# A change to a kernel

A Trainium2 kernel in Tile for eight cores. Each change is traced through the code before it is run; then its result is given, and at the end why.

## The reference

~~~python
import numpy as np
import jax
import jax.numpy as jnp
def _softmax(x, axis=-1):
    return jax.nn.softmax(x, axis=axis)
def _gelu(x):
    return jax.nn.gelu(x, approximate=True)
def _silu(x):
    return jax.nn.silu(x)
def _sigmoid(x):
    return jax.nn.sigmoid(x)
def _layernorm(x, axis=-1, eps=1e-05):
    m = jnp.mean(x, axis=axis, keepdims=True)
    v = jnp.var(x, axis=axis, keepdims=True)
    return (x - m) / jnp.sqrt(v + eps)
def _scatter_add(tgt, idx, src, axis=0):
    return tgt.at[idx].add(src)
def _segment_sum(src, seg, n):
    return jax.ops.segment_sum(src, seg, n)
kernel_name = 'mk_prb_d1_jaxref_r4_48e697'
def setup_float32(seed: int=0):
    np.random.seed(seed)
    _w = jnp.asarray
    def _L0_attn_setup():
        import jax, jax.numpy as jnp
        import numpy as np
        B, N, D = (4, 1024, 256)
        H, F = (16, 128)
        HD = D // H
        key = jax.random.key(0)
        k1, k2, k3, k4, k5 = jax.random.split(key, 5)
        x = jax.random.normal(k1, (B, N, D), dtype=jnp.float32)
        W_qkv = jax.random.normal(k2, (3 * D, D), dtype=jnp.float32) * np.sqrt(2.0 / D)
        proj = jax.random.normal(k3, (H, HD, F), dtype=jnp.float32) / np.sqrt(HD)
        W_out = jax.random.normal(k4, (D, D), dtype=jnp.float32) * np.sqrt(2.0 / D)
        b_out = jnp.zeros((D,), dtype=jnp.float32)
        return {'x': x, 'W_qkv': W_qkv, 'proj': proj, 'W_out': W_out, 'b_out': b_out}
    _L0_attn_in = _L0_attn_setup()
    def _L0_ffn_setup():
        import jax, jax.numpy as jnp
        import numpy as np
        from jax import lax
        D = 256
        H = 1024
        E = 8
        TOPK = 2
        key = jax.random.key(0)
        ks = jax.random.split(key, 7)
        s = 0.02
        return {'x': jax.random.normal(ks[0], (2, 512, D), dtype=jnp.float32), 'W1': jax.random.normal(ks[1], (E, D, H), dtype=jnp.float32) * s, 'b1': jnp.zeros((E, H), dtype=jnp.float32), 'W2': jax.random.normal(ks[2], (E, H, D), dtype=jnp.float32) * s, 'b2': jnp.zeros((E, D), dtype=jnp.float32), 'Wr': jax.random.normal(ks[3], (D, E), dtype=jnp.float32) * s, 'br': jnp.zeros((E,), dtype=jnp.float32)}
    _L0_ffn_in = _L0_ffn_setup()
    _d = {'L0_attn_x': _L0_attn_in['x'], 'L0_attn_W_qkv': _L0_attn_in['W_qkv'], 'L0_attn_proj': _L0_attn_in['proj'], 'L0_attn_W_out': _L0_attn_in['W_out'], 'L0_attn_b_out': _L0_attn_in['b_out'], 'L0_ffn_W1': _L0_ffn_in['W1'], 'L0_ffn_b1': _L0_ffn_in['b1'], 'L0_ffn_W2': _L0_ffn_in['W2'], 'L0_ffn_b2': _L0_ffn_in['b2'], 'L0_ffn_Wr': _L0_ffn_in['Wr'], 'L0_ffn_br': _L0_ffn_in['br']}
    _x0 = _d['L0_attn_x']
    _d['L0_attn_x'] = jax.random.normal(jax.random.fold_in(jax.random.key(0), 1), (8, 512, 256), dtype=_x0.dtype)
    del _x0
    return _d
def reference_float32(L0_attn_x, L0_attn_W_qkv, L0_attn_proj, L0_attn_W_out, L0_attn_b_out, L0_ffn_W1, L0_ffn_b1, L0_ffn_W2, L0_ffn_b2, L0_ffn_Wr, L0_ffn_br):
    def _L0_attn_ref(x, W_qkv, proj, W_out, b_out):
        import jax, jax.numpy as jnp
        import numpy as np
        B, N, D = (4, 1024, 256)
        H, F = (16, 128)
        HD = D // H
        b, n, d = x.shape
        qkv = x @ W_qkv.T
        q, k, v = jnp.split(qkv, 3, axis=-1)
        reshp = lambda t: t.reshape(b, n, H, HD).transpose(0, 2, 1, 3)
        q, k, v = (reshp(q), reshp(k), reshp(v))
        q_p = jax.nn.elu(jnp.einsum('bhnd,hdf->bhnf', q, proj)) + 1.0
        k_p = jax.nn.elu(jnp.einsum('bhnd,hdf->bhnf', k, proj)) + 1.0
        kv = jnp.einsum('bhnf,bhnd->bhfd', k_p, v)
        attn = jnp.einsum('bhnf,bhfd->bhnd', q_p, kv)
        k_sum = k_p.sum(axis=2)
        z = 1.0 / (jnp.einsum('bhnf,bhf->bhn', q_p, k_sum) + 1e-08)
        attn = attn * z[..., None]
        attn = attn.transpose(0, 2, 1, 3).reshape(b, n, d)
        return attn @ W_out.T + b_out
    def _L0_ffn_ref(x, W1, b1, W2, b2, Wr, br):
        import jax, jax.numpy as jnp
        import numpy as np
        from jax import lax
        D = 256
        H = 1024
        E = 8
        TOPK = 2
        B, S, _ = x.shape
        xf = x.reshape(-1, D)
        logits = xf @ Wr + br
        topv, _ = lax.top_k(logits, TOPK)
        thresh = topv[:, TOPK - 1:TOPK]
        masked = jnp.where(logits >= thresh, logits, -jnp.inf)
        weights = jax.nn.softmax(masked, axis=-1)
        h = jax.nn.gelu(jnp.einsum('td,edh->eth', xf, W1) + b1[:, None, :], approximate=False)
        expert_out = jnp.einsum('eth,ehd->etd', h, W2) + b2[:, None, :]
        out = jnp.einsum('etd,te->td', expert_out, weights)
        return out.reshape(B, S, D)
    x = L0_attn_x
    xn = _layernorm(x, axis=-1)
    x = x + _L0_attn_ref(xn, L0_attn_W_qkv, L0_attn_proj, L0_attn_W_out, L0_attn_b_out) + _L0_ffn_ref(xn, L0_ffn_W1, L0_ffn_b1, L0_ffn_W2, L0_ffn_b2, L0_ffn_Wr, L0_ffn_br)
    return x
_drawn_inputs = setup_float32
def setup_float32(seed=0):
    import zlib
    import numpy as np
    out = dict(_drawn_inputs(seed))
    spreads = {'L0_attn_b_out': (0.0, 0.1),
     'L0_ffn_b1': (0.0, 0.319),
     'L0_ffn_b2': (0.0, 0.1),
     'L0_ffn_br': (0.0, 0.1)}
    factors = {'L0_attn_proj': 3.951}
    for name, (base, spread) in spreads.items():
        noise = np.random.default_rng([zlib.crc32(name.encode()), seed]).standard_normal(out[name].shape)
        drawn = base * np.exp(spread * noise) if base else spread * noise
        out[name] = jnp.asarray(drawn.astype(out[name].dtype))
    for name, factor in factors.items():
        out[name] = (out[name] * factor).astype(out[name].dtype)
    return out
def setup_inputs():
    return {k: jnp.asarray(v).astype(jnp.bfloat16) for k, v in setup_float32(0).items()}
def reference(**inputs):
    out = reference_float32(**{k: v.astype(jnp.float32) for k, v in inputs.items()})
    return jax.tree.map(lambda v: v.astype(jnp.bfloat16), out)
~~~

## The kernel

This version passes the check below. Lines that stand in the diff are not repeated here, as marked.

~~~python
import numpy as np
# ... lines 2 to 13 stand in the diff
    nc = tc.nc
    out = outs[0]
    x_d = ins["L0_attn_x"]
    wqkv_d, proj_d = ins["L0_attn_W_qkv"], ins["L0_attn_proj"]
    wout_d, bout_d = ins["L0_attn_W_out"], ins["L0_attn_b_out"]
# ... lines 19 to 196 stand in the diff
            an = wp.tile([128, 16, 16], BF16, name="an")
            nc.vector.tensor_tensor(out=an[:], in0=at[:, :, 0:16], in1=z[:].to_broadcast([128, 16, 16]), op=ALU.mult)
            tp = pmm.tile([128, 2, 128], BF16, name="tp", tag="mm")
            for c in range(2):
# ... lines 201 to 229 stand in the diff
            inc = cc.remote_dma_broadcast_einops(every[:], mine[:].rearrange("p i d -> p (i d)"), remote_sem=recv, repeat="R p f -> S p R f")
            cc.wait_inc(recv, inc, acquire=[every[:]])
        nc.sync.dma_start(out=out.rearrange("r (i p) d -> p r i d", p=128), in_=every[:].rearrange("p r (i d) -> p r i d", d=256))
~~~

## The check

Each version is built for the chip and then run in the instruction-level simulator with its race detector on. The run must end, and the outputs must be finite and agree with the reference within bounds. A version can fail by a data race, a semaphore race, a deadlock, NaN or inf, wrong values, a read of memory that it has not written, or a refusal by the build. The simulator fills memory that was never written with NaN and refuses most reads of bytes that still belong to an earlier tile. Tile gives a tile its slot at its first write; tiles of one tag take their slots in the order in which the code first writes them, while other ready work may be reordered; a deadlock over slots is found when the kernel is built.

## Change 1, to the kernel above

~~~diff
--- before.py
+++ after.py
@@ -2,12 +2,20 @@
 import ml_dtypes
 from concourse import mybir
 import concourse.bass as bass
+from concourse.bass_types import dram_disjoint_views
 F32 = mybir.dt.float32
 BF16 = mybir.dt.bfloat16
+F16 = mybir.dt.float16
+I32 = mybir.dt.int32
+U32 = mybir.dt.uint32
+ET = mybir.EngineType
 AF = mybir.ActivationFunctionType
 ALU = mybir.AluOpType
 AX = mybir.AxisListType
 ALLM = ("core_a", "core_b", "hbm")
+NB = 15
+NS = NB * 128
+ROW = 260
 def input_shard_spec():
     return {"L0_attn_x": (ALLM, None, None)}
 def kernel(tc, ins, outs):
@@ -19,178 +27,293 @@
     w1_d, b1_d = ins["L0_ffn_W1"], ins["L0_ffn_b1"]
     w2_d, b2_d = ins["L0_ffn_W2"], ins["L0_ffn_b2"]
     wr_d, br_d = ins["L0_ffn_Wr"], ins["L0_ffn_br"]
-    cst = np.zeros((128, 129), np.float32)
-    cst[:, 0:128] = np.eye(128)
+    cb = np.zeros((128, 128 + 128 + 272), np.float32)
+    cb[:, 0:128] = np.eye(128)
+    cb[:, 128:256] = np.triu(np.ones((128, 128)), 1)
+    bm = np.zeros((128, 4, 4, 17))
     for j in range(4):
-        cst[32 * j + 16, 128] = 1.0
-    cst_d = nc.inline_tensor(cst.astype(ml_dtypes.bfloat16))
-    onev_d = nc.inline_tensor(np.ascontiguousarray(cst[:, 128:129]))
+        bm[32 * j:32 * j + 16, :, j, :] = 1.0
+    cb[:, 256:528] = bm.reshape(128, 272)
+    cb_d = nc.inline_tensor(cb.astype(ml_dtypes.bfloat16))
+    it_d = nc.inline_tensor(np.broadcast_to(np.arange(512), (128, 512)).astype(np.float16))
+    cf = np.zeros((128, 7 * 8 + 8 + 8 + 8), np.float32)
+    cf[:, 0:56] = np.repeat(np.arange(7), 8)[None]
+    cf[:, 56:64] = np.repeat(np.arange(128)[:, None] + 128 * np.arange(4)[None], 2, axis=1)
+    cf[:, 64:72] = 128 * np.arange(8) + 1
+    cf[:, 72:80] = 896 - 128 * np.arange(8)
+    cf_d = nc.inline_tensor(cf)
     with tc.sbuf_pool(name="const", bufs=1) as cp, \
          tc.sbuf_pool(name="work", bufs=3) as wp, \
-         tc.psum_pool(name="big", bufs=2) as pbig, \
-         tc.psum_pool(name="mm", bufs=2) as pmm, \
+         tc.tile_pool(name="dram", bufs=1, space=bass.MemoryType.DRAM) as dp, \
+         tc.psum_pool(name="phi", bufs=3) as pphi, \
+         tc.psum_pool(name="mm", bufs=3) as pmm, \
          tc.psum_pool(name="acc", bufs=1) as pacc:
         x_sb = cp.tile([128, 4, 256], BF16, name="x_sb")
         nc.sync.dma_start(out=x_sb[:], in_=x_d[0].rearrange("(i p) d -> p i d", p=128))
-        ident = cp.tile([128, 129], BF16, name="ident")
-        nc.scalar.dma_start(out=ident[:], in_=cst_d[:, :])
-        onev = cp.tile([128, 1], F32, name="onev")
-        nc.scalar.dma_start(out=onev[:], in_=onev_d[:, :])
-        idn = ident[:, 0:128]
+        cbs = cp.tile([128, 528], BF16, name="cbs")
+        nc.scalar.dma_start(out=cbs[:], in_=cb_d[:, :])
+        idn, triu, bmask = cbs[:, 0:128], cbs[:, 128:256], cbs[:, 256:528].rearrange("p (g f) -> p g f", g=4)
         wq_sb = cp.tile([128, 6, 256], BF16, name="wq_sb")
-        nc.sync.dma_start(out=wq_sb[:], in_=wqkv_d.rearrange("(r p) d -> p r d", p=128))
-        proj_sb = cp.tile([128, 4, 128], BF16, name="proj_sb")
-        nc.gpsimd.memset(proj_sb[:], 1.0)
+        wq_v = wqkv_d.rearrange("(r p) d -> p r d", p=128)
+        nc.sync.dma_start(out=wq_sb[:], in_=wq_v)
         wr_sb = cp.tile([128, 2, 8], BF16, name="wr_sb")
         nc.scalar.dma_start(out=wr_sb[:], in_=wr_d.rearrange("(c p) e -> p c e", p=128))
         br_sb = cp.tile([1, 8], BF16, name="br_sb")
         nc.scalar.dma_start(out=br_sb[:], in_=br_d[None, :])
+        cfs = cp.tile([128, 80], F32, name="cfs")
+        nc.scalar.dma_start(out=cfs[:], in_=cf_d[:, :])
+        proj_sb = cp.tile([128, 4, 128], BF16, name="proj_sb")
+        nc.vector.memset(proj_sb[:], 0.0)
         pj = proj_d.rearrange("(g j) d f -> j d g f", j=4)
         for j in range(4):
-            nc.scalar.dma_start(out=proj_sb[32 * j:32 * j + 16, :, :], in_=pj[j])
+            nc.sync.dma_start(out=proj_sb[32 * j:32 * j + 16, :, :], in_=pj[j])
+        b1_sb = cp.tile([64, 128], BF16, name="b1_sb")
+        nc.sync.dma_start(out=b1_sb[:], in_=b1_d.rearrange("e (m p) -> (e m) p", p=128))
+        iotat = cp.tile([128, 512], F16, name="iotat")
+        nc.sync.dma_start(out=iotat[:], in_=it_d[:, :])
         wo_sb = cp.tile([128, 2, 256], BF16, name="wo_sb")
         nc.sync.dma_start(out=wo_sb[:], in_=wout_d.rearrange("(r p) d -> p r d", p=128))
         bb_sb = cp.tile([9, 256], BF16, name="bb_sb")
-        nc.scalar.dma_start(out=bb_sb[0:8, :], in_=b2_d[:, :])
-        nc.scalar.dma_start(out=bb_sb[8:9, :], in_=bout_d[None, :])
-        b1_sb = cp.tile([64, 128], BF16, name="b1_sb")
-        nc.scalar.dma_start(out=b1_sb[:], in_=b1_d.rearrange("e (m p) -> (e m) p", p=128))
+        nc.sync.dma_start(out=bb_sb[0:8, :], in_=b2_d[:, :])
+        nc.sync.dma_start(out=bb_sb[8:9, :], in_=bout_d[None, :])
         w1_sb = cp.tile([128, 8, 2, 1024], BF16, name="w1_sb")
         w2_sb = cp.tile([128, 8, 8, 256], BF16, name="w2_sb")
         for e in range(8):
             nc.sync.dma_start(out=w1_sb[:, e], in_=w1_d[e].rearrange("(c p) h -> p c h", p=128))
+        for e in range(8):
             nc.sync.dma_start(out=w2_sb[:, e], in_=w2_d[e].rearrange("(m p) d -> p m d", p=128))
-        ones_row = cp.tile([1, 128], BF16, name="ones_row")
-        nc.vector.memset(ones_row[:], 1.0)
+        xg_t = dp.tile([NS, ROW], BF16, name="xg_d")
+        xg_d = xg_t[:, :]
+        views = dram_disjoint_views(xg_d, 8)
+        zero = cp.tile([128, ROW], BF16, name="zero")
+        nc.gpsimd.memset(zero[:], 0.0)
+        nc.gpsimd.dma_start(out=xg_d.rearrange("(b p) r -> p b r", p=128), in_=zero[:].rearrange("p (o r) -> p o r", o=1).to_broadcast([128, NB, ROW]))
+        mhalf = cp.tile([128, 4, 1], F32, name="mhalf")
+        nc.gpsimd.memset(mhalf[:], -0.5)
         wt = cp.tile([128, 2, 2, 16, 32], BF16, name="wt")
         nc.gpsimd.memset(wt[:], 0.0)
         vext = cp.tile([128, 4, 16, 17], BF16, name="vext")
         nc.gpsimd.memset(vext[:], 1.0)
+        kn = cp.tile([128, 4, 16, 32], BF16, name="kn")
+        nc.gpsimd.memset(kn[:], 0.0)
+        onesq = cp.tile([128, 128], BF16, name="onesq")
+        nc.vector.memset(onesq[:], 1.0)
         wcat = cp.tile([128, 4, 9], BF16, name="wcat")
         nc.vector.memset(wcat[:], 1.0)
+        z3 = cp.tile([128, 3, 16], F32, name="z3")
+        nc.vector.memset(z3[:], 0.0)
+        cum = cp.tile([128, 5, 8], BF16, name="cum")
+        nc.vector.memset(cum[:, 0, :], 0.0)
         mv = cp.tile([128, 4, 2], F32, name="mv")
         for i in range(4):
             st = wp.tile([128, 6], F32, name="st")
             nc.vector.bn_stats(out=st[:], in_=x_sb[:, i, :])
             nc.vector.bn_aggr(out=mv[:, i, :], in_=st[:])
-        eps = cp.tile([128, 1], F32, name="eps")
-        nc.vector.memset(eps[:], 1e-5)
         rstd = cp.tile([128, 4, 1], F32, name="rstd")
-        nc.scalar.activation(rstd[:], mv[:, :, 1:2], AF.Sqrt, bias=eps[:])
-        nc.vector.reciprocal(rstd[:], rstd[:])
-        xn = cp.tile([128, 4, 256], BF16, name="xn")
-        for i in range(4):
-            nc.vector.tensor_scalar(out=xn[:, i, :], in0=x_sb[:, i, :], scalar1=mv[:, i, 0:1],
+        nc.vector.tensor_scalar(out=rstd[:], in0=mv[:, :, 1:2], scalar1=1e-5, scalar2=None, op0=ALU.add)
+        nc.gpsimd.tensor_tensor(out=rstd[:], in0=rstd[:], in1=mhalf[:], op=ALU.pow)
+        pay = cp.tile([128, 4, 2, ROW], BF16, name="pay")
+        xn = [pay[:, i, 0, 0:256] for i in range(4)]
+        for i in range(4):
+            nc.vector.tensor_scalar(out=xn[i], in0=x_sb[:, i, :], scalar1=mv[:, i, 0:1],
                                     scalar2=rstd[:, i, :], op0=ALU.subtract, op1=ALU.mult)
+        for i in range(4):
+            nc.gpsimd.tensor_copy(pay[:, i, 1, 0:256], xn[i])
+        nc.gpsimd.tensor_copy(pay[:, :, :, 256:258].bitcast(F32), cfs[:, 56:64].rearrange("p (i c o) -> p i c o", i=4, o=1))
         xnT = cp.tile([128, 2, 512], BF16, name="xnT")
         tp = pmm.tile([128, 2, 512], BF16, name="tp", tag="mm")
-        for c in range(2):
-            for i in range(4):
-                nc.tensor.transpose(out=tp[:, c, i * 128:(i + 1) * 128], in_=xn[:, i, c * 128:(c + 1) * 128], identity=idn)
+        for i in range(4):
+            for c in range(2):
+                nc.tensor.transpose(out=tp[:, c, i * 128:(i + 1) * 128], in_=xn[i][:, c * 128:(c + 1) * 128], identity=idn)
         nc.vector.tensor_copy(xnT[:], tp[:])
-        for qk in range(2):
+        with tc.high_priority():
+            lg = pmm.tile([128, 4, 8], F32, name="lg", tag="mm")
+            for i in range(4):
+                for c in range(2):
+                    nc.tensor.matmul(lg[:, i, :], lhsT=xnT[:, c, i * 128:(i + 1) * 128], rhs=wr_sb[:, c, :], start=(c == 0), stop=False)
+                nc.tensor.matmul(lg[:, i, :], lhsT=onesq[0:1, :], rhs=br_sb[:], start=False, stop=True)
+            lgs = cp.tile([128, 4, 8], F32, name="lgs")
+            nc.vector.tensor_copy(lgs[:], lg[:])
+            mx = cp.tile([128, 4, 8], F32, name="mx")
+            for i in range(4):
+                nc.vector.max(out=mx[:, i, :], in_=lgs[:, i, :])
+            mask = cp.tile([128, 4, 8], BF16, name="mask")
+            nc.vector.tensor_tensor(out=mask[:], in0=lgs[:], in1=mx[:, :, 1:2].to_broadcast([128, 4, 8]), op=ALU.is_ge)
+            ew = cp.tile([128, 4, 8], F32, name="ew")
+            nc.vector.tensor_tensor(out=ew[:], in0=lgs[:], in1=mx[:, :, 0:1].to_broadcast([128, 4, 8]), op=ALU.subtract)
+            nc.scalar.activation(ew[:], ew[:], AF.Exp)
+            for i in range(4):
+                nc.vector.tensor_tensor(out=cum[:, i + 1, :], in0=cum[:, i, :], in1=mask[:, i, :], op=ALU.add)
+            pp = pmm.tile([128, 5, 8], F32, name="pp", tag="mm")
+            nc.tensor.matmul(pp[:].rearrange("p i e -> p (i e)"), lhsT=onesq[:], rhs=cum[:].rearrange("p i e -> p (i e)"), start=True, stop=False, skip_group_check=True)
+            nc.tensor.matmul(pp[:, 0:4, :].rearrange("p i e -> p (i e)"), lhsT=triu, rhs=mask[:].rearrange("p i e -> p (i e)"), start=False, stop=True, skip_group_check=True)
+            pos = cp.tile([128, 5, 8], F32, name="pos")
+            nc.vector.tensor_copy(pos[:], pp[:])
+            cnt = pos[:, 4, :]
+            za, zb, zi = z3[:, 0], z3[:, 1], z3[:, 2]
+            nc.vector.tensor_scalar(out=za[:, 8:16], in0=cnt, scalar1=128.0, scalar2=None, op0=ALU.is_gt)
+            nc.vector.scalar_tensor_tensor(out=za[:, 8:16], in0=cnt, scalar=256.0, in1=za[:, 8:16], op0=ALU.is_gt, op1=ALU.add)
+            nc.vector.scalar_tensor_tensor(out=za[:, 8:16], in0=cnt, scalar=384.0, in1=za[:, 8:16], op0=ALU.is_gt, op1=ALU.add)
+            nc.vector.tensor_tensor(out=zb[:, 8:16], in0=za[:, 8:16], in1=za[:, 7:15], op=ALU.add)
+            nc.vector.tensor_tensor(out=za[:, 8:16], in0=zb[:, 8:16], in1=zb[:, 6:14], op=ALU.add)
+            nc.vector.tensor_tensor(out=zi[:, 8:16], in0=za[:, 8:16], in1=za[:, 4:12], op=ALU.add)
+            dl = cp.tile([128, 1, 8], F32, name="dl")
+            nc.vector.scalar_tensor_tensor(out=dl[:, 0, :], in0=zi[:, 7:15], scalar=128.0, in1=cfs[:, 72:80], op0=ALU.mult, op1=ALU.add)
+            sk = cp.tile([128, 4, 8], F32, name="sk")
+            nc.vector.scalar_tensor_tensor(out=sk[:], in0=pos[:, 0:4, :], scalar=128.0, in1=dl[:].to_broadcast([128, 4, 8]), op0=ALU.is_ge, op1=ALU.mult)
+            nc.vector.tensor_tensor(out=sk[:], in0=sk[:], in1=pos[:, 0:4, :], op=ALU.add)
+            nc.vector.tensor_tensor(out=sk[:], in0=sk[:], in1=cfs[:, 64:72].rearrange("p (o e) -> p o e", o=1).to_broadcast([128, 4, 8]), op=ALU.add)
+            nc.vector.tensor_tensor(out=sk[:], in0=sk[:], in1=mask[:], op=ALU.mult)
+            sl = cp.tile([128, 4, 8], F32, name="sl")
+            for i in range(4):
+                nc.vector.max(out=sl[:, i, :], in_=sk[:, i, :])
+            idx = cp.tile([128, 4, 2], U32, name="idx")
+            nc.vector.tensor_scalar(out=idx[:], in0=sl[:, :, 0:2], scalar1=-1.0, scalar2=None, op0=ALU.add)
+            nc.vector.tensor_tensor(out=ew[:], in0=ew[:], in1=mask[:], op=ALU.mult)
+            sm = cp.tile([128, 4, 1], F32, name="sm")
+            nc.vector.reduce_sum(out=sm[:], in_=ew[:], axis=AX.X)
+            nc.vector.reciprocal(sm[:], sm[:])
+            wgt = cp.tile([128, 4, 8], F32, name="wgt")
+            nc.vector.tensor_tensor(out=wgt[:], in0=ew[:], in1=sm[:].to_broadcast([128, 4, 8]), op=ALU.mult)
+            for c in range(2):
+                wc = wp.tile([128, 4, 8], F32, name="wc")
+                nc.vector.tensor_tensor(out=wc[:], in0=sk[:], in1=sl[:, :, c:c + 1].to_broadcast([128, 4, 8]), op=ALU.is_equal)
+                nc.vector.tensor_tensor(out=wc[:], in0=wc[:], in1=wgt[:], op=ALU.mult)
+                nc.vector.reduce_sum(out=pay[:, :, c, 258:260].bitcast(F32), in_=wc[:], axis=AX.X)
+            for i in range(4):
+                for c in range(2):
+                    nc.gpsimd.indirect_dma_start(out=views[2 * i + c], out_offset=bass.IndirectOffsetOnAxis(ap=idx[:, i, c:c + 1], axis=0),
+                                                 in_=pay[:, i, c, :], in_offset=None, bounds_check=NS - 1, oob_is_err=False)
+            bl = cp.tile([128, 7, 8], F32, name="bl")
+            nc.vector.tensor_tensor(out=bl[:], in0=zi[:, 8:16].rearrange("p (o e) -> p o e", o=1).to_broadcast([128, 7, 8]),
+                                    in1=cfs[:, 0:56].rearrange("p (k e) -> p k e", e=8), op=ALU.is_le)
+            ei = cp.tile([128, 7, 1], F32, name="ei")
+            nc.vector.reduce_sum(out=ei[:], in_=bl[:], axis=AX.X)
+            eint = cp.tile([1, 8], I32, name="eint")
+            nc.vector.tensor_scalar(out=eint[:, 0:7], in0=ei[0:1, :, 0], scalar1=7.0, scalar2=None, op0=ALU.min)
+        nc.vector.tensor_copy(wcat[:, :, 0:8], wgt[:])
+        qkT = cp.tile([128, 2, 4, 512], BF16, name="qkT")
+        wkv = cp.tile([128, 2, 512], BF16, name="wkv")
+        def wtrans(r0):
             tp = pmm.tile([128, 2, 2, 128], BF16, name="tp", tag="mm")
             for r in range(2):
                 for c in range(2):
-                    nc.tensor.transpose(out=tp[:, c, r, :], in_=wq_sb[:, qk * 2 + r, c * 128:(c + 1) * 128], identity=idn)
-            for c in range(2):
-                nc.vector.tensor_copy(wt[:, c, qk, :, 0:16], tp[:, c].rearrange("p r (h d) -> p (r h) d", d=16))
-        wvT = cp.tile([128, 2, 256], BF16, name="wvT")
-        tp = pmm.tile([128, 2, 256], BF16, name="tp", tag="mm")
-        for r in range(2):
-            for c in range(2):
-                nc.tensor.transpose(out=tp[:, c, r * 128:(r + 1) * 128], in_=wq_sb[:, 4 + r, c * 128:(c + 1) * 128], identity=idn)
-        nc.vector.tensor_copy(wvT[:], tp[:])
+                    nc.tensor.transpose(out=tp[:, c, r, :], in_=wq_sb[:, r0 + r, c * 128:(c + 1) * 128], identity=idn)
+            return tp
+        def qk_proj(qk):
+            for g in range(4):
+                ps = pmm.tile([128, 512], F32, name="ps", tag="mm")
+                for c in range(2):
+                    nc.tensor.matmul(ps[:], lhsT=wt[:, c, qk, 4 * g:4 * g + 4, :].rearrange("p h d -> p (h d)"), rhs=xnT[:, c, :], start=(c == 0), stop=(c == 1))
+                nc.scalar.copy(qkT[:, qk, g, :], ps[:])
+        tk = wtrans(2)
+        for c in range(2):
+            nc.vector.tensor_copy(wt[:, c, 1, :, 0:16], tk[:, c].rearrange("p r (h d) -> p (r h) d", d=16))
+        nc.scalar.copy(wkv[:, :, 0:256], tk[:].rearrange("p c r f -> p c (r f)"))
+        tv = wtrans(4)
+        nc.scalar.copy(wkv[:, :, 256:512], tv[:].rearrange("p c r f -> p c (r f)"))
+        qk_proj(1)
+        for i in range(4):
+            ps = pmm.tile([128, 512], F32, name="ps", tag="mm")
+            for c in range(2):
+                nc.tensor.matmul(ps[:], lhsT=xnT[:, c, i * 128:(i + 1) * 128], rhs=wkv[:, c, :], start=(c == 0), stop=(c == 1))
+            nc.scalar.copy(kn[:, i, :, 0:16], ps[:, 0:256].rearrange("p (h d) -> p h d", d=16))
+            nc.vector.tensor_copy(vext[:, i, :, 0:16], ps[:, 256:512].rearrange("p (h d) -> p h d", d=16))
+        vneg = cp.tile([128, 4, 16, 17], BF16, name="vneg")
+        nc.gpsimd.tensor_scalar(out=vneg[:], in0=vext[:], scalar1=-1.0, scalar2=None, op0=ALU.mult)
+        last_exp = [None]
+        def elup(ps, e, t):
+            nc.vector.tensor_scalar(out=t, in0=ps, scalar1=0.0, scalar2=None, op0=ALU.min)
+            last_exp[0] = nc.scalar.activation(e, t, AF.Exp)
+        kv_ps = pacc.tile([128, 272], F32, name="kv_ps", tag="acc")
+        first = [True]
+        for i in range(4):
+            for j in range(4):
+                ps = pphi.tile([128, 512], F32, name="pb", tag="phi")
+                for g in range(4):
+                    nc.tensor.matmul(ps[:, g * 128:(g + 1) * 128], lhsT=qkT[32 * j:32 * j + 32, 1, g, i * 128:(i + 1) * 128],
+                                     rhs=proj_sb[32 * j:32 * j + 32, g, :], start=True, stop=True, tile_position=(32 * j, 0))
+                e = wp.tile([128, 512], BF16, name="e")
+                t = wp.tile([128, 512], BF16, name="t")
+                elup(ps[:], e[:], t[:])
+                for g in range(4):
+                    h = 4 * g + j
+                    nc.tensor.matmul(kv_ps[:, h * 17:(h + 1) * 17], lhsT=t[:, g * 128:(g + 1) * 128], rhs=vneg[:, i, h, :],
+                                     start=first[0], stop=False, skip_group_check=True)
+                    first[0] = False
+                    nc.tensor.matmul(kv_ps[:, h * 17:(h + 1) * 17], lhsT=e[:, g * 128:(g + 1) * 128], rhs=vext[:, i, h, :],
+                                     start=False, stop=False, skip_group_check=True)
+            if i == 0:
+                tq = wtrans(0)
+                for c in range(2):
+                    nc.vector.tensor_copy(wt[:, c, 0, :, 0:16], tq[:, c].rearrange("p r (h d) -> p (r h) d", d=16))
+                qk_proj(0)
+        m_ps = pmm.tile([128, 4, 68], F32, name="m_ps", tag="mm")
+        for i in range(4):
+            for g in range(4):
+                nc.tensor.matmul(m_ps[:, g, :], lhsT=kn[:, i, 4 * g:4 * g + 4, :].rearrange("p h d -> p (h d)"),
+                                 rhs=vext[:, i, 4 * g:4 * g + 4, :].rearrange("p h d -> p (h d)"), start=(i == 0 and g == 0), stop=(i == 3), skip_group_check=True)
+        m_bd = cp.tile([128, 4, 68], BF16, name="m_bd")
+        nc.vector.tensor_tensor(out=m_bd[:], in0=m_ps[:], in1=bmask, op=ALU.mult)
+        for g in range(4):
+            nc.tensor.matmul(kv_ps[:, g * 68:(g + 1) * 68], lhsT=proj_sb[:, g, :], rhs=m_bd[:, g, :], start=False, stop=True, skip_group_check=True)
+        projT = cp.tile([128, 4, 128], BF16, name="projT")
+        tp = pmm.tile([128, 4, 128], BF16, name="tp", tag="mm")
+        for g in range(4):
+            nc.tensor.transpose(out=tp[:, g, :], in_=proj_sb[:, g, :], identity=idn)
+        nc.scalar.copy(projT[:], tp[:])
+        kv = cp.tile([128, 272], BF16, name="kv")
+        nc.vector.tensor_copy(kv[:], kv_ps[:])
+        kvn = cp.tile([128, 272], BF16, name="kvn")
+        nc.vector.tensor_scalar(out=kvn[:], in0=kv[:], scalar1=-1.0, scalar2=None, op0=ALU.mult)
+        p_ps = pmm.tile([128, 4, 68], F32, name="p_ps", tag="mm")
+        for g in range(4):
+            nc.tensor.matmul(p_ps[:, g, :], lhsT=projT[:, g, :], rhs=kv[:, g * 68:(g + 1) * 68], start=True, stop=True)
+        p_bd = cp.tile([128, 4, 68], BF16, name="p_bd")
+        nc.vector.tensor_tensor(out=p_bd[:], in0=p_ps[:], in1=bmask, op=ALU.mult)
+        qe = cp.tile([128, 16, 512], BF16, name="qe")
+        qt = cp.tile([128, 16, 512], BF16, name="qt")
+        for g in range(4):
+            for j in range(4):
+                ps = pphi.tile([128, 512], F32, name="pb", tag="phi")
+                nc.tensor.matmul(ps[:], lhsT=proj_sb[32 * j:32 * j + 32, g, :], rhs=qkT[32 * j:32 * j + 32, 0, g, :],
+                                 start=True, stop=True, tile_position=(32 * j, 0))
+                elup(ps[:], qe[:, 4 * g + j, :], qt[:, 4 * g + j, :])
         woT = cp.tile([128, 2, 256], BF16, name="woT")
         tp = pmm.tile([128, 2, 256], BF16, name="tp", tag="mm")
         for r in range(2):
             for c in range(2):
                 nc.tensor.transpose(out=tp[:, c, r * 128:(r + 1) * 128], in_=wo_sb[:, r, c * 128:(c + 1) * 128], identity=idn)
-        nc.vector.tensor_copy(woT[:], tp[:])
-        b1T = cp.tile([128, 64], F32, name="b1T")
+        nc.scalar.copy(woT[:], tp[:])
+        b1T = cp.tile([128, 8, 8], F32, name="b1T")
         tp = pmm.tile([128, 64], BF16, name="tp", tag="mm")
-        nc.tensor.transpose(out=tp[:], in_=b1_sb[:], identity=ident[0:64, 0:64])
-        nc.vector.tensor_copy(b1T[:], tp[:])
-        lg = pmm.tile([128, 4, 8], F32, name="lg", tag="mm")
-        for i in range(4):
-            for c in range(2):
-                nc.tensor.matmul(lg[:, i, :], lhsT=xnT[:, c, i * 128:(i + 1) * 128], rhs=wr_sb[:, c, :], start=(c == 0), stop=False)
-            nc.tensor.matmul(lg[:, i, :], lhsT=ones_row[:], rhs=br_sb[:], start=False, stop=True)
-        lgs = cp.tile([128, 4, 8], F32, name="lgs")
-        nc.vector.tensor_copy(lgs[:], lg[:])
-        mx = cp.tile([128, 4, 8], F32, name="mx")
-        for i in range(4):
-            nc.vector.max(out=mx[:, i, :], in_=lgs[:, i, :])
-        mask = cp.tile([128, 4, 8], F32, name="mask")
-        nc.vector.tensor_tensor(out=mask[:], in0=lgs[:], in1=mx[:, :, 1:2].to_broadcast([128, 4, 8]), op=ALU.is_ge)
-        ew = cp.tile([128, 4, 8], F32, name="ew")
-        nc.vector.tensor_tensor(out=ew[:], in0=lgs[:], in1=mx[:, :, 0:1].to_broadcast([128, 4, 8]), op=ALU.subtract)
-        nc.scalar.activation(ew[:], ew[:], AF.Exp)
-        nc.vector.tensor_tensor(out=ew[:], in0=ew[:], in1=mask[:], op=ALU.mult)
-        sm = cp.tile([128, 4, 1], F32, name="sm")
-        nc.vector.reduce_sum(out=sm[:], in_=ew[:], axis=AX.X)
-        nc.vector.reciprocal(sm[:], sm[:])
-        wgt = cp.tile([128, 4, 8], F32, name="wgt")
-        nc.vector.tensor_tensor(out=wgt[:], in0=ew[:], in1=sm[:].to_broadcast([128, 4, 8]), op=ALU.mult)
-        nc.vector.tensor_copy(wcat[:, :, 0:8], wgt[:])
-        qkT = cp.tile([128, 2, 4, 512], BF16, name="qkT")
-        for qk in (1, 0):
+        nc.tensor.transpose(out=tp[:], in_=b1_sb[:], identity=idn[0:64, 0:64])
+        nc.vector.tensor_copy(b1T[:].rearrange("p e m -> p (e m)"), tp[:])
+        xg = cp.tile([128, NB, ROW], BF16, name="xg")
+        xg_v = xg_d.rearrange("(b p) r -> p b r", p=128)
+        for lo, hi in ((0, 4), (4, 8), (8, 12), (12, 15)):
+            nc.sync.dma_start(out=xg[:, lo:hi, :], in_=xg_v[:, lo:hi, :])
+        xgT = cp.tile([128, NB, 2, 128], BF16, name="xgT")
+        for lo, hi in ((0, 4), (4, 8), (8, 12), (12, 15)):
+            tp = pmm.tile([128, 4, 2, 128], BF16, name="tp", tag="mm")
+            for b in range(lo, hi):
+                for c in range(2):
+                    nc.tensor.transpose(out=tp[:, b - lo, c, :], in_=xg[:, b, c * 128:(c + 1) * 128], identity=idn)
+            nc.scalar.copy(xgT[:, lo:hi], tp[:, 0:hi - lo])
+        tokw = xg[:, :, 256:260].bitcast(F32)
+        regs = [nc.values_load(eint[0:1, k:k + 1], engines=[ET.PE, ET.DVE], min_val=0, max_val=7) for k in range(7)]
+        acc = pacc.tile([128, 4, 256], F32, name="acc_ps", tag="acc")
+        for i in range(2):
+            nc.tensor.matmul(acc[:, 2 * i:2 * i + 2, :].rearrange("p i d -> p (i d)"), lhsT=idn, rhs=x_sb[:, 2 * i:2 * i + 2, :].rearrange("p i d -> p (i d)"),
+                             start=True, stop=False, skip_group_check=True)
+        for i in range(4):
+            at = pmm.tile([128, 16, 17], F32, name="at", tag="mm")
+            ts = slice(i * 128, (i + 1) * 128)
+            for h in range(16):
+                nc.tensor.matmul(at[:, h, :], lhsT=qe[:, h, ts], rhs=kv[:, h * 17:(h + 1) * 17], start=(h == 0), stop=False, skip_group_check=True)
+                nc.tensor.matmul(at[:, h, :], lhsT=qt[:, h, ts], rhs=kvn[:, h * 17:(h + 1) * 17], start=False, stop=False, skip_group_check=True)
             for g in range(4):
-                ps = pmm.tile([128, 512], F32, name="ps", tag="mm")
-                for c in range(2):
-                    nc.tensor.matmul(ps[:], lhsT=wt[:, c, qk, 4 * g:4 * g + 4, :].rearrange("p h d -> p (h d)"), rhs=xnT[:, c, :], start=(c == 0), stop=(c == 1))
-                nc.scalar.copy(qkT[:, qk, g, :], ps[:])
-        for i in range(4):
-            ps = pmm.tile([128, 256], F32, name="ps", tag="mm")
-            for c in range(2):
-                nc.tensor.matmul(ps[:], lhsT=xnT[:, c, i * 128:(i + 1) * 128], rhs=wvT[:, c, :], start=(c == 0), stop=(c == 1))
-            nc.vector.tensor_copy(vext[:, i, :, 0:16], ps[:].rearrange("p (h d) -> p h d", d=16))
-        kv_ps = pacc.tile([128, 272], F32, name="kv_ps", tag="acc")
-        negone = cp.tile([128, 1], F32, name="negone")
-        nc.vector.memset(negone[:], -1.0)
-        cnt = [0]
-        def elup(ps, dst):
-            e = wp.tile([128, 2, 512], BF16, name="e")
-            t = wp.tile([128, 2, 512], BF16, name="t")
-            if cnt[0] % 5 in (1, 3):
-                nc.vector.tensor_scalar(out=t[:], in0=ps[:], scalar1=0.0, scalar2=None, op0=ALU.min)
-                nc.scalar.activation(e[:], t[:], AF.Exp)
-            else:
-                nc.scalar.activation(t[:], ps[:], AF.Relu, scale=-1.0)
-                nc.scalar.activation(e[:], t[:], AF.Exp, scale=-1.0)
-            cnt[0] += 1
-            nc.vector.scalar_tensor_tensor(out=dst, in0=ps[:], scalar=0.0, in1=e[:], op0=ALU.max, op1=ALU.add)
-        for i in range(4):
-            for jp in range(2):
-                ps = pbig.tile([128, 2, 512], F32, name="pb", tag="big")
-                for jj in range(2):
-                    j = 2 * jp + jj
-                    for g in range(4):
-                        nc.tensor.matmul(ps[:, jj, g * 128:(g + 1) * 128], lhsT=qkT[32 * j:32 * j + 32, 1, g, i * 128:(i + 1) * 128],
-                                         rhs=proj_sb[32 * j:32 * j + 32, g, :], start=True, stop=True, tile_position=(32 * j, 0))
-                kp = wp.tile([128, 2, 512], BF16, name="kp")
-                elup(ps, kp[:])
-                for jj in range(2):
-                    for g in range(4):
-                        h = 4 * g + 2 * jp + jj
-                        nc.tensor.matmul(kv_ps[:, h * 17:(h + 1) * 17], lhsT=kp[:, jj, g * 128:(g + 1) * 128], rhs=vext[:, i, h, :],
-                                         start=(i == 0 and jp == 0 and jj == 0 and g == 0), stop=(i == 3), skip_group_check=True)
-        kv = cp.tile([128, 272], BF16, name="kv")
-        nc.vector.tensor_copy(kv[:], kv_ps[:])
-        qp = cp.tile([128, 16, 512], BF16, name="qp")
-        for g in range(4):
-            for jp in range(2):
-                ps = pbig.tile([128, 2, 512], F32, name="pb", tag="big")
-                for jj in range(2):
-                    j = 2 * jp + jj
-                    nc.tensor.matmul(ps[:, jj, :], lhsT=proj_sb[32 * j:32 * j + 32, g, :], rhs=qkT[32 * j:32 * j + 32, 0, g, :],
-                                     start=True, stop=True, tile_position=(32 * j, 0))
-                elup(ps, qp[:, 4 * g + 2 * jp:4 * g + 2 * jp + 2, :])
-        acc = cp.tile([128, 4, 256], F32, name="acc")
-        for i in range(4):
-            at = pmm.tile([128, 16, 17], F32, name="at", tag="mm")
-            for h in range(16):
-                nc.tensor.matmul(at[:, h, :], lhsT=qp[:, h, i * 128:(i + 1) * 128], rhs=kv[:, h * 17:(h + 1) * 17], start=True, stop=True)
+                nc.tensor.matmul(at[:, 4 * g:4 * g + 4, :].rearrange("p h d -> p (h d)"), lhsT=qkT[:, 0, g, ts], rhs=p_bd[:, g, :], start=False, stop=True, skip_group_check=True)
             z = wp.tile([128, 16, 1], F32, name="z")
             nc.vector.tensor_scalar(out=z[:], in0=at[:, :, 16:17], scalar1=1e-8, scalar2=None, op0=ALU.add)
             nc.vector.reciprocal(z[:], z[:])
@@ -201,29 +324,56 @@
                 nc.tensor.transpose(out=tp[:, c, :], in_=an[:].rearrange("p h d -> p (h d)")[:, c * 128:(c + 1) * 128], identity=idn)
             anT = wp.tile([128, 2, 128], BF16, name="anT")
             nc.vector.tensor_copy(anT[:], tp[:])
-            tw = pmm.tile([9, 128], BF16, name="tw", tag="mm")
-            nc.tensor.transpose(out=tw[:], in_=wcat[:, i, :], identity=idn)
+            twp = pmm.tile([9, 128], BF16, name="twp", tag="mm")
+            nc.tensor.transpose(out=twp[:], in_=wcat[:, i, :], identity=idn)
             wT = wp.tile([9, 128], BF16, name="wT")
-            nc.vector.tensor_copy(wT[:], tw[:])
-            ps = pmm.tile([128, 256], F32, name="ps", tag="mm")
-            for c in range(2):
-                nc.tensor.matmul(ps[:], lhsT=anT[:, c, :], rhs=woT[:, c, :], start=(c == 0), stop=False)
-            nc.tensor.matmul(ps[:], lhsT=wT[:], rhs=bb_sb[:], start=False, stop=True)
-            nc.vector.tensor_tensor(out=acc[:, i, :], in0=ps[:], in1=x_sb[:, i, :], op=ALU.add)
+            nc.vector.tensor_copy(wT[:], twp[:])
+            for c in range(2):
+                nc.tensor.matmul(acc[:, i, :], lhsT=anT[:, c, :], rhs=woT[:, c, :], start=False, stop=False, skip_group_check=True)
+            nc.tensor.matmul(acc[:, i, :], lhsT=wT[:], rhs=bb_sb[:], start=False, stop=False, skip_group_check=True)
+        def ffn1(b):
+            bb = b1T[:, b, :] if b < 8 else b1T[:, bass.ds(regs[b - 8], 1), :].rearrange("p o m -> p (o m)")
+            hp = wp.tile([128, 8, 128], BF16, name="hp")
+            for q in range(2):
+                ps = pphi.tile([128, 4, 128], F32, name="pb", tag="phi")
+                for mm in range(4):
+                    m = 4 * q + mm
+                    for c in range(2):
+                        if b < 8:
+                            lw = w1_sb[:, b, c, m * 128:(m + 1) * 128]
+                        else:
+                            lw = w1_sb[:, bass.ds(regs[b - 8], 1), c, m * 128:(m + 1) * 128].rearrange("p o f -> p (o f)")
+                        nc.tensor.matmul(ps[:, mm, :], lhsT=lw, rhs=xgT[:, b, c, :], start=(c == 0), stop=(c == 1))
+                nc.vector.tensor_tensor(out=hp[:, 4 * q:4 * q + 4, :], in0=ps[:], in1=bb[:, 4 * q:4 * q + 4].rearrange("p (m o) -> p m o", o=1).to_broadcast([128, 4, 128]), op=ALU.add)
+            hT = wp.tile([128, 8, 128], BF16, name="hT")
+            nc.scalar.activation(hT[:], hp[:], AF.Gelu)
+            return hT
+        def ffn2(b, hT):
+            S = wp.tile([128, 512], F16, name="S")
+            nc.vector.tensor_scalar(out=S[:], in0=iotat[:], scalar1=tokw[:, b, 0:1], scalar2=tokw[:, b, 1:2], op0=ALU.is_equal, op1=ALU.mult)
+            py = pmm.tile([128, 256], F32, name="py", tag="mm")
+            for m in range(8):
+                rw = w2_sb[:, b, m, :] if b < 8 else w2_sb[:, bass.ds(regs[b - 8], 1), m, :].rearrange("p o f -> p (o f)")
+                nc.tensor.matmul(py[:], lhsT=hT[:, m, :], rhs=rw, start=(m == 0), stop=(m == 7))
+            y = wp.tile([128, 256], BF16, name="y")
+            nc.scalar.copy(y[:], py[:])
+            return S, y
+        def comb(S, y, last):
+            for i in range(4):
+                nc.tensor.matmul(acc[:, i, :], lhsT=S[:, i * 128:(i + 1) * 128], rhs=y[:], start=False, stop=last, skip_group_check=True)
+        q1, q2 = [], []
+        for b in range(NB):
+            q1.append((b, ffn1(b)))
+            if len(q1) > 1:
+                q2.append(ffn2(*q1.pop(0)))
+            if len(q2) > 1:
+                comb(*q2.pop(0), False)
+        q2.append(ffn2(*q1.pop(0)))
+        comb(*q2.pop(0), False)
+        comb(*q2.pop(0), True)
         mine = cp.tile([128, 4, 256], BF16, name="mine")
-        for e in range(8):
-            hT = wp.tile([128, 8, 512], BF16, name="hT")
-            for m in range(8):
-                ps = pbig.tile([128, 512], F32, name="pb", tag="big")
-                for c in range(2):
-                    nc.tensor.matmul(ps[:], lhsT=w1_sb[:, e, c, m * 128:(m + 1) * 128], rhs=xnT[:, c, :], start=(c == 0), stop=(c == 1))
-                nc.scalar.activation(hT[:, m, :], ps[:], AF.Gelu, bias=b1T[:, e * 8 + m:e * 8 + m + 1])
-            for i in range(4):
-                ps = pmm.tile([128, 256], F32, name="ps", tag="mm")
-                for m in range(8):
-                    nc.tensor.matmul(ps[:], lhsT=hT[:, m, i * 128:(i + 1) * 128], rhs=w2_sb[:, e, m, :], start=(m == 0), stop=(m == 7))
-                dst = mine if e == 7 else acc
-                nc.vector.scalar_tensor_tensor(out=dst[:, i, :], in0=ps[:], scalar=wgt[:, i, e:e + 1], in1=acc[:, i, :], op0=ALU.mult, op1=ALU.add)
+        for i in range(4):
+            nc.vector.tensor_copy(mine[:, i, :], acc[:, i, :])
         every = cp.tile([128, 8, 1024], BF16, name="every")
         with tc.collective(replica_groups=[list(range(8))], shared_outs=[every[:]], sems=1) as cc:
             (recv,) = cc.sems
~~~

### Trace

1. Hunk list.
- Header: new dtypes, `NB=15`, `NS=1920`, `ROW=260`, `dram_disjoint_views`.
- Setup: constants `cb`, `it`, `cf`; DRAM pool; PSUM tags `phi` (3), `mm` (3), `acc` (1); zero fill of `xg_d`.
- Layernorm: power -0.5 on GpSimd; `xn` lives inside `pay`.
- Routing: counts, slots, scatter by `idx`, `eint` registers.
- Attention: elu split into `e`, `t` and a linear part through `m_bd` and `p_bd`.
- FFN: 15 gathered blocks, combined by `S` into PSUM `acc`.
- The collective is unchanged.

2. PSUM banks. A `phi` tile is 512 fp32, one bank, three slots. The largest `mm` tile is 2×512 bf16 or 512 fp32, one bank, three slots. Tag `acc` holds `kv_ps` (1088 B) and then `acc_ps` (4×256×4 = 4096 B, two banks). 3+3+2 = 8, exactly the eight banks.

3. Can the shared `acc` slot lock up? `kv_ps` is last read by `nc.vector.tensor_copy(kv[:], kv_ps[:])`, written before `acc` is. Nothing needed by that copy waits on `acc_ps`, so the slot frees.

4. SBUF. Large tiles: `w1`, `w2` 32768 each, `qe`+`qt` 32768, `every` 16384, `qkT` 8192, `xg` 7800, `xgT` 7680, together 138360 B. The other constants come to about 40000 B. Work tags times three: `hp` 6144, `hT` 6144, `S`, `e`, `t` 3072 each, `y`, `an`, `anT` 1536 each, small ones about 1400, near 27500. The total is about 206000 B against about 212,800 usable: it fits by roughly 7 KB.

5. Linear attention identity. elu(x)+1 = exp(t) + x − t with t = min(x,0). `kv_ps` receives t·`vneg`, e·`vext`, then proj·`m_bd`. `kn` row 32j+d multiplies all 68 columns, and `bmask` keeps row block j with column block j. Column g·68+j·17 equals (4g+j)·17, the same head. `proj_sb` rows 16–31 of each strip are zero from the memset, so the padding adds nothing.

6. Flags in `kv_ps`. Only i=0, j=0, g=0 `t` carries start; it clears the bank. The `e` matmul of h=0 adds. At g=1, h=4 finds clear bits, overwrites, and then adds. The Trainium skill's PSUM page describes this idiom for groups on disjoint columns. The last trip i=3, j=3 adds, and the `m_bd` matmuls add to every column. `m_ps` and `at` follow the same pattern, with start only on their first matmul.

7. Do row tiles share a bank at once? `tile_position=(32 * j, 0)` now has one j per `pb` tile. j=0,1,2 take slots 0,1,2; j=3 reuses slot 0 only after the `tensor_scalar` min has read it. No two row tiles write one bank together.

8. Query side. `p_ps[32j+d]` = Σf proj·kv, masked per head; `at` sums qe·kv − qt·kv + q·P. With x of standard deviation near 6, cancellation of −t against q·P leaves bf16 rounding errors of a fraction of a percent of the terms, averaged over 128 features. That is a precision cost, not a wrong formula.

9. Routing slots. `cum[:,i]` counts earlier tiles, `triu` strictly earlier partitions, so `pos` is the exclusive rank; `cum[:,4]` gives `cnt`. Three thresholds give the overflow blocks, and shifts 1, 2, 4 with zero columns 0–7 yield an inclusive prefix in `zi`. Rank 5 of expert 3: 384+1+5, minus 1 = 389. Rank 130 with exclusive prefix 2: 130+256+896 = 1282 = 1024+2·128+2. Correct.

10. Can overflow exceed seven blocks? The sum of ceil(cnt/128) over k used experts is below 8+k for 1024 assignments, so overflow is at most 7 and slots reach at most 1919, within `bounds_check=NS - 1`. For `eint`, the count of prefixes ≤ k names the expert; unused blocks give 8, clamped to 7.

11. Payload. Columns 0–255 come from `xn` or its copy, 256–257 from token numbers, 258–259 from `wc` sums for c=0 and 1. Byte 512 is 4-aligned. All bytes are written before each scatter. `sk` of unchosen experts is 0 while `sl` is at least 1, so `is_equal` selects one expert.

12. DRAM order: zero fill, eight scatters, four loads of `xg_v`. The Trainium skill's DMA page says one queue orders nothing between two DMAs' writes; a semaphore is needed. `views` derive from the tile's own `xg_d`, while fill and load go through `xg_d` itself. Scatters hit distinct rows, so only fill→scatter and scatter→load need an edge. Those go through Tile's tracking; the helper's body is not printed, and no printed line drops the edge. This is the riskiest place.

13. Unfilled slots hold zeros: token 0, weight 0, so `S` is zero and gelu(b1) stays finite. Nothing is unwritten.

14. Operand legality. GpSimd touches only SBUF or DRAM: `rstd`, `pay`, `vneg`. `tensor_scalar` on `ps` has one PSUM input. `S` is fp16 against bf16 `y`, both 2-byte; the Trainium skill does not say that such a mix is refused. The dynamic slices stay within 0–7, loaded for PE and DVE, the two engines using them: `lw`/`rw` on PE, `bb` on DVE.

15. FFN trips. b=0 queues ffn1; b=1 runs ffn2(0); b=2 runs ffn2(1) and comb(0); b=14 runs ffn2(13) and comb(12); the tail does 13 and then 14 with stop. At most two `hT` and two or three `S`/`y` are live against three slots, and each comb precedes the next reuse. For i=0,1 the identity matmul starts each `acc` bank; everything later uses start=False. b2 and b_out enter through `wT` and `bb_sb`.

16. `mine` copies follow the last comb, and the broadcast's wait lines remain. ACT and DVE both read `tk`, same bank; Tile serializes same-bank pairs of two engines.

17. Weighing: no fault follows from the printed lines. The riskiest new access is the scatter through `views`, closed by `views = dram_disjoint_views(xg_d, 8)` being taken from the tracked tile and by unique slots. Remaining doubt lies in that helper, the fp16/bf16 matmul and `pow` on GpSimd. The forecast is a pass.

Verdict before the run: it passes the check (chance of passing: 75 in 100).

### Result

The version produced NaN or inf.

~~~text
concourse.bass_interp.WorkerFailure: Worker process crashed during simulation: 1 (exit code 1), 2 (exit code 1), 3 (exit code 1), 4 (exit code 1), 5 (exit code 1), 6 (exit code 1), 7 (exit code 1), 8 (exit code 1)
Worker 1 raised bass_rust.NonfiniteError: pay_195 has 1 nan elements, 0.0030048076923076925%
(The other workers' errors are in this exception's `raised`, and on stderr.)
~~~

## Trying a fix

The message reports one NaN among `pay`'s elements; 0.0030048% is 1 in 33280 = 128·260, one scatter's source `pay[:, i, c, :]`, read as BF16. Columns 258 and 259 there are one fp32 weight, written through `.bitcast(F32)`. Its low 16 bits are arbitrary mantissa bits; when their exponent part is all ones, that half is a BF16 NaN although the weight is finite. The change set this off by declaring `xg_t` and the scatter's source as BF16. The loads into `xg` repeat the slip. A repair can carry each row in 32-bit elements: an fp32 word whose upper half is a finite BF16 is finite. Rounding `wgt` to BF16 would also clear the low half, but costs precision. Fill, scatter and load are therefore retyped together.

~~~diff
--- before.py
+++ after.py
@@ -83,10 +83,10 @@
         for e in range(8):
             nc.sync.dma_start(out=w2_sb[:, e], in_=w2_d[e].rearrange("(m p) d -> p m d", p=128))
-        xg_t = dp.tile([NS, ROW], BF16, name="xg_d")
+        xg_t = dp.tile([NS, ROW // 2], F32, name="xg_d")
         xg_d = xg_t[:, :]
         views = dram_disjoint_views(xg_d, 8)
-        zero = cp.tile([128, ROW], BF16, name="zero")
+        zero = cp.tile([128, ROW // 2], F32, name="zero")
         nc.gpsimd.memset(zero[:], 0.0)
-        nc.gpsimd.dma_start(out=xg_d.rearrange("(b p) r -> p b r", p=128), in_=zero[:].rearrange("p (o r) -> p o r", o=1).to_broadcast([128, NB, ROW]))
+        nc.gpsimd.dma_start(out=xg_d.rearrange("(b p) r -> p b r", p=128), in_=zero[:].rearrange("p (o r) -> p o r", o=1).to_broadcast([128, NB, ROW // 2]))
         mhalf = cp.tile([128, 4, 1], F32, name="mhalf")
         nc.gpsimd.memset(mhalf[:], -0.5)
@@ -184,5 +184,5 @@
                 for c in range(2):
                     nc.gpsimd.indirect_dma_start(out=views[2 * i + c], out_offset=bass.IndirectOffsetOnAxis(ap=idx[:, i, c:c + 1], axis=0),
-                                                 in_=pay[:, i, c, :], in_offset=None, bounds_check=NS - 1, oob_is_err=False)
+                                                 in_=pay[:, i, c, :].bitcast(F32), in_offset=None, bounds_check=NS - 1, oob_is_err=False)
             bl = cp.tile([128, 7, 8], F32, name="bl")
             nc.vector.tensor_tensor(out=bl[:], in0=zi[:, 8:16].rearrange("p (o e) -> p o e", o=1).to_broadcast([128, 7, 8]),
@@ -293,5 +293,5 @@
         xg_v = xg_d.rearrange("(b p) r -> p b r", p=128)
         for lo, hi in ((0, 4), (4, 8), (8, 12), (12, 15)):
-            nc.sync.dma_start(out=xg[:, lo:hi, :], in_=xg_v[:, lo:hi, :])
+            nc.sync.dma_start(out=xg[:, lo:hi, :].bitcast(F32), in_=xg_v[:, lo:hi, :])
         xgT = cp.tile([128, NB, 2, 128], BF16, name="xgT")
         for lo, hi in ((0, 4), (4, 8), (8, 12), (12, 15)):
~~~

Rows stay 520 bytes, now 130 fp32 words, so space, slots and row indices are unchanged. Every word ends in a finite upper half, and later reads take columns 0 to 255 as BF16 and 256 to 259 as fp32. The casts start at even BF16 offsets and span even lengths. The new risk is the helper's handling of an fp32 tensor; a larger one is a race around `views` or a wrong value that the NaN hid. A pass is likely. Chance of passing: 82 in 100.

The patched version stopped with an error in the simulator.

~~~text
concourse.bass_interp.WorkerFailure: Worker process crashed during simulation: 1 (exit code 1), 2 (exit code 1), 3 (exit code 1), 4 (exit code 1), 5 (exit code 1), 6 (exit code 1), 7 (exit code 1), 8 (exit code 1)
Worker 1 raised AssertionError: dram_disjoint_views violated on 'xg_d_159': p1 write StridedArrayDescriptor(base=0, dims=[(520, 1920), (4, 130), (1, 4)]) overlaps p0 write (inst I-289)
(The other workers' errors are in this exception's `raised`, and on stderr.)
~~~

### A second try, on top of the first

The NaN is gone: the first fault was cured, and one that it hid now shows. The message says that view p1's write overlaps p0's on `xg_d_159`. The descriptor starts at 0 and spans 1920 rows of 520 bytes, all of `xg_d`. Each scatter picks its rows at run time from `idx`, so the write is reported with the whole tensor as its extent. The ranks make the rows distinct, but the promise made by `dram_disjoint_views(xg_d, 8)` is evidently judged by those extents, and eight whole-tensor writes cannot keep it. A repair can give the scatters an order instead of that promise. Writing each through `xg_d` lets Tile order them against one another, the fill and the loads; the `views` line, which set this off, goes.

~~~diff
--- before.py
+++ after.py
@@ -85,5 +85,4 @@
         xg_t = dp.tile([NS, ROW // 2], F32, name="xg_d")
         xg_d = xg_t[:, :]
-        views = dram_disjoint_views(xg_d, 8)
         zero = cp.tile([128, ROW // 2], F32, name="zero")
         nc.gpsimd.memset(zero[:], 0.0)
@@ -183,5 +182,5 @@
             for i in range(4):
                 for c in range(2):
-                    nc.gpsimd.indirect_dma_start(out=views[2 * i + c], out_offset=bass.IndirectOffsetOnAxis(ap=idx[:, i, c:c + 1], axis=0),
+                    nc.gpsimd.indirect_dma_start(out=xg_d, out_offset=bass.IndirectOffsetOnAxis(ap=idx[:, i, c:c + 1], axis=0),
                                                  in_=pay[:, i, c, :].bitcast(F32), in_offset=None, bounds_check=NS - 1, oob_is_err=False)
             bl = cp.tile([128, 7, 8], F32, name="bl")
~~~

With every access going through `xg_d`, Tile sees overlapping writes and makes each scatter wait for the fill and the scatter before it; the loads wait for all. The chain runs in program order, so it closes no cycle, and it needs no space. Rows, payload and 32-bit typing stay. What remains is code after the scatters, perhaps not yet reached in a run: registers, dynamic slices, the mixed fp16 and bf16 matmul and the final accuracy. Chance of passing: 80 in 100.

The patched version passed the check.

The runs confirm both causes. The first patch was run alone and cleared the first message; the second was run only on top of the first. The patched version was not run on a chip. The retyping moves the same bytes and only quiets the finiteness check. The second patch adds more order than distinct rows need, giving up the scatters' overlap; the second message concerns the promise of disjoint views and does not show two scatters writing one row. How the helper judges extents was inferred from the message. "that half is a BF16 NaN" needs a nonzero mantissa; otherwise it is inf. The import of `dram_disjoint_views` is now unused.

## Why change 1 failed

The deciding rule, read off the message's element count, is that the simulator judges finiteness in the dtype of the access. 254 of 65536 low-half patterns are bf16 NaN: about 0.5 expected per scatter and 4 per core. Before the change no routing weight travelled by DMA: `wgt` was read as fp32.

The second rule, read off the second message, is that a scatter by `idx` under declared disjoint views counts with its static extent, here the whole tensor, however distinct the rows.

On a chip the scatter and the load copy bf16 to bf16 without a cast, the transposes read only columns 0–255, and the bitcast restores the weight, so only the checker objects (not run).

The trace in hindsight. Step 11 went wrong. It reads "Byte 512 is 4-aligned. All bytes are written before each scatter", and of the stored bytes it checks alignment and initialisation only. It did not ask what each 16-bit half denotes to a BF16 read. The check states that NaN or inf fails, and the BF16 declaration of `pay`, the `.bitcast(F32)` on columns 258:260 and the scatter's uncast source were all printed.

Step 13 looked for non-finite values only in unfilled slots and overlooked the filled ones.

Step 12 rightly called the scatter through `views` a risky place, but rested on distinct rows and on Tile's tracking. It did not ask what extent a write with run-time rows shows to a promise of disjoint views. Step 17 was false in saying that "no fault follows from the printed lines", and in calling the risk of the scatter closed by the tracked tile and unique slots. It left doubt in that helper, and the second message bore the doubt out. The counts in steps 2, 9, 10 and 15 hold on recounting.

To carry over. When a change packs fp32 values by `bitcast` into a bf16 tile that a DMA or another access then reads as bf16, check whether either 16-bit half can be a bf16 NaN or inf pattern; arbitrary low mantissa bits can, while small integers cannot. When it declares views disjoint, check the extents that the writes show, since rows chosen at run time may count as the whole tensor.
